# A change to a kernel

A Trainium2 kernel in Tile for eight cores. Each change is traced through the code before it is run; then its result is given, and at the end why.

## The inputs

From the reference program:

~~~python
kernel_name = 'mk_xattn_seq_d1_seqx_r8_1af5b7'
_drawn_inputs = setup_float32
def setup_float32(seed: int=0):
    np.random.seed(seed)
    _w = jnp.asarray
    def _rec_inputs():
        import jax
        import jax.numpy as jnp
        _rk = jax.random.key(0)
        x = -0.0002928 + 1 * jax.random.normal(jax.random.fold_in(_rk, 1), (16, 100, 128), jnp.float32)
        _lenS = 100 - jax.random.randint(jax.random.fold_in(_rk, 7), (16,), 0, max(1, 100 // 4) + 1, jnp.int32)
        _lenS2 = 1444 - jax.random.randint(jax.random.fold_in(_rk, 8), (16,), 0, max(1, 1444 // 4) + 1, jnp.int32)
        _ctx_1024P = jax.random.normal(jax.random.fold_in(_rk, 11), (16, 16, 128), jnp.float32)
        _ctx_1024c = jax.random.dirichlet(jax.random.fold_in(_rk, 511), 0.3 * jnp.ones((16,), jnp.float32), (16, 1444))
        _ctx_1024t = jnp.einsum('bsk,bkd->bsd', _ctx_1024c, _ctx_1024P)
        _ctx_1024t = _ctx_1024t * jax.lax.rsqrt(jnp.mean(jnp.square(_ctx_1024t)) + 1e-12) * 0.953939
        ctx_1024 = -1.39393e-06 + 0.999914 * (_ctx_1024t + 0.3 * jax.random.normal(jax.random.fold_in(_rk, 611), (16, 1444, 128), jnp.float32))
        return (x, ctx_1024)
    x, ctx_1024 = _rec_inputs()
    def _L0_xattn_setup():
        import jax, jax.numpy as jnp
        import numpy as np
        NUM_HEADS = 16
        NEG = jnp.float32(-2 ** 32 + 1)
        key = jax.random.key(0)
        ks = jax.random.split(key, 6)
        B, S, D = (2, 256, 128)
        init = (2.0 / (D + D)) ** 0.5
        return {'queries': jax.random.normal(ks[0], (B, S, D), jnp.float32), 'keys': jax.random.normal(ks[1], (B, S, D), jnp.float32), 'values': jax.random.normal(ks[2], (B, S, D), jnp.float32), 'Wq': jax.random.normal(ks[3], (D, D), jnp.float32) * init, 'bq': jnp.zeros((D,), jnp.float32), 'Wk': jax.random.normal(ks[4], (D, D), jnp.float32) * init, 'bk': jnp.zeros((D,), jnp.float32), 'Wv': jax.random.normal(ks[5], (D, D), jnp.float32) * init, 'bv': jnp.zeros((D,), jnp.float32)}
    _L0_xattn_all = _L0_xattn_setup()
    _L0_xattn_in = {k: v for k, v in _L0_xattn_all.items() if k in ('Wq', 'bq', 'Wk', 'bk', 'Wv', 'bv')}
    del _L0_xattn_all
    return {'x': x, 'ctx_1024': ctx_1024, 'L0_xattn_Wq': _L0_xattn_in['Wq'], 'L0_xattn_bq': _L0_xattn_in['bq'], 'L0_xattn_Wk': _L0_xattn_in['Wk'], 'L0_xattn_bk': _L0_xattn_in['bk'], 'L0_xattn_Wv': _L0_xattn_in['Wv'], 'L0_xattn_bv': _L0_xattn_in['bv']}
def setup_float32(seed=0):
    import zlib
    import numpy as np
    out = dict(_drawn_inputs(seed))
    spreads = {'L0_xattn_bq': (0.0, 0.8), 'L0_xattn_bk': (0.0, 2.0), 'L0_xattn_bv': (0.0, 0.1)}
    factors = {}
    for name, (base, spread) in spreads.items():
        noise = np.random.default_rng([zlib.crc32(name.encode()), seed]).standard_normal(out[name].shape)
        drawn = base * np.exp(spread * noise) if base else spread * noise
        out[name] = jnp.asarray(drawn.astype(out[name].dtype))
    for name, factor in factors.items():
        out[name] = (out[name] * factor).astype(out[name].dtype)
    return out
def setup_inputs():
    return {k: jnp.asarray(v).astype(jnp.bfloat16) for k, v in setup_float32(0).items()}
~~~

## The kernel

This version passes the check below.

~~~python
from contextlib import ExitStack
import concourse.tile as tile
from concourse import mybir, bass
from concourse.libnrt import ArmIdentity, PhysicalAddress, get_dma_mask_from_physical
F32 = mybir.dt.float32
BF16 = mybir.dt.bfloat16
I32 = mybir.dt.int32
ALU = mybir.AluOpType
ACTF = mybir.ActivationFunctionType
AX = mybir.AxisListType
ENG = mybir.EngineType
NB = 2
SQ = 100
SK = 1444
NT = 11
REM = SK - NT * 128
H = 16
DH = 8
SCALE = 1.0 / DH ** 0.5
CH = 3
TP = 6
NP = 16
BOUND = 60.0
NEG = -2.0 ** 32 + 1
ORDER = (
    "wvp xt1 k0.2.4* v0.0.3 s2 k0.4.6* S3 p0.0 t0.6.9 p0.1 t0.9.11 p0.2 p1.0 p1.1 S4 t1.6.9 v0.3.6 p1.2 "
    "s5 p2.0 p2.1 k0.6.9 p2.2 s6 p3.0 s7 p3.1 t1.0.3 p3.2 k0.9.11 p4.0 p4.1 S8 m16 left kl vl p4.2 v0.6.9 p5.0 s9 p5.1 p5.2 p6.0 "
    "p6.1 m0.1 q1 s10 m0.0 p6.2 p7.0 t1.3.6 S11 p7.1 k1.0.3 S12 p7.2 p8.0 m1.3 S13 v0.9.11 p8.1 p8.2 s14 p9.0 "
    "p9.1 p9.2 S15 k1.3.6 p10.0 p10.1 S16 k1.6.9 t1.9.11 S17 v1.3.6 p10.2 S18 qmask p11.0 p11.1 m1.0 s19 p11.2 "
    "p12.0 p12.1 p12.2 v1.0.3 m0.2 p13.0 p13.1 p13.2 s20 p14.0 p14.1 k1.9.11 s21 spread p15.0 p15.1 p15.2 "
    "S22 m0.3 m1.2 p16.0 F0 v1.9.11 S23 p16.1 p16.2 p17.0 p17.1 p17.2 p18.0 p18.1 m1.1 s24 v1.6.9 bounds p18.2 "
    "S25 p19.0 p19.1 p19.2 p20.0 p20.1 s26 p20.2 p21.0 p21.1 p21.2 p22.0 p22.1 p22.2 p23.0 p23.1 s27 p23.2 p24.0 "
    "p24.1 p24.2 bmm p25.0 s28 p25.1 p25.2 flag p26.0 p26.1 p26.2 s29 p27.0 p27.1 F1 p27.2 s30 p28.0 p28.1 p28.2 "
    "p29.0 p29.1 p29.2 p30.0 s31 p31.0 "
)
def input_shard_spec():
    ax = ("core_a", "core_b", "hbm")
    return {"x": (ax, None, None), "ctx_1024": (ax, None, None)}
def kernel(tc, ins, outs):
    nc = tc.nc
    x, ctx = ins["x"], ins["ctx_1024"]
    out = outs[0]
    PSUM = bass.MemoryType.PSUM
    es = ExitStack()
    with es:
        cp = es.enter_context(tc.tile_pool(name="const", bufs=1))
        ps = es.enter_context(tc.tile_pool(name="ps", bufs=2, space=PSUM))
        pa = es.enter_context(tc.tile_pool(name="pa", bufs=1, space=PSUM))
        pr = es.enter_context(tc.tile_pool(name="pr", bufs=1, space=PSUM))
        def sb(name, shape, dt=BF16, **kw):
            return cp.tile(shape, dt, name=name, **kw)
        wq, wk, wv = sb("wq", [128, 128]), sb("wk", [128, 128]), sb("wv", [128, 128])
        bqr = sb("bqr", [128, 128])
        bkc = sb("bkc", [128, 1])
        bvr, bv3, bvp = sb("bvr", [128, 128]), sb("bv3", [128, 3, 129]), sb("bvp", [128, 128])
        xs = sb("xs", [SQ, NB, 128])
        cx = sb("cx", [128, TP, 128])
        cl = sb("cl", [128, NB, 128])
        ctl, ktl = sb("ctl", [128, NB, 128]), sb("ktl", [128, NB, 128])
        ktm = [sb(f"ktm{b}", [128, 18, REM]) for b in range(NB)]
        vlt = sb("vlt", [128, NB, 144])
        vlm = [sb(f"vlm{b}", [128, 6, 27]) for b in range(NB)]
        rowm = sb("rowm", [128, 3])
        qf = [sb(f"qf{b}", [128, SQ]) for b in range(NB)]
        qh = [sb(f"qh{b}", [128, 2, SQ]) for b in range(NB)]
        bk = [sb("bk0", [128, 4 * (NT - TP), 32]), sb("bk1", [128, 4 * NT, 32])]
        ident, ones = sb("ident", [128, 128]), sb("ones", [128, SQ])
        ones1 = sb("ones1", [128, 128])
        fill = sb("fill", [128, 512])
        m4, m18 = sb("m4", [128, 4], F32), sb("m18", [128, 18], F32)
        m16 = m18[:, 0:H]
        m4x = sb("m4x", [128, 4, SQ])
        pch = [sb(f"pch{i}", [128, 4 * CH, 128]) for i in range(NP)]
        wva = sb("wva", [128, 129])
        kb1, kb2 = sb("kb1", [128, 1], F32), sb("kb2", [128, 1], F32)
        xt = sb("xt", [128, NB, SQ])
        qbd = [sb(f"qbd{b}", [128, 4, SQ]) for b in range(NB)]
        qz = [sb(f"qz{b}", [128, H, SQ]) for b in range(NB)]
        ct = [sb(f"ct{b}", [128, NT, 128]) for b in range(NB)]
        kt = [sb(f"kt{b}", [128, NT, 128]) for b in range(NB)]
        vt = [sb(f"vt{b}", [128, NT, 144]) for b in range(NB)]
        pieces = [(0, 0, H), (1, 0, 12), (1, 12, H)]
        rp = [sb(f"rp{i}", [SQ, 8 * (h1 - h0)]) for i, (b, h0, h1) in enumerate(pieces)]
        rx = [sb(f"rx{i}", [SQ, 7, 8 * (h1 - h0)]) for i, (b, h0, h1) in enumerate(pieces)]
        phys_of = {ArmIdentity(k, n=128).logical: k for k in range(128)}
        qm = sb("qm", [SQ, NB], F32)
        kmx = [sb(f"kmx{b}", [128, 5], F32) for b in range(NB)]
        okc = sb("okc", [128, 2 * H + 2])
        thr = sb("thr", [1, 2 * H + 2], F32)
        bad, bads = sb("bad", [1, 16]), sb("bads", [1, 8, 16])
        flag = sb("flag", [1, 1], I32)
        kt3, q3 = sb("kt3", [64, 4, 128]), sb("q3", [64, 4, SQ])
        acc_t = []
        def acc():
            if not acc_t:
                acc_t.append(pa.tile([128, NB, H, 9], F32, name="acc", tag="acc"))
            return acc_t[0]
        acc_started = [False, False]
        setup = []
        acc2_t = []
        def acc2():
            if not acc2_t:
                acc2_t.append(pr.tile([128, 512], F32, name="acc2", tag="prb")[:, 0:36].rearrange("p (h e) -> p h e", e=9))
            return acc2_t[0]
        def load_blocks(eng, b, j0, j1):
            k0 = (TP * 128 if b == 0 else 0)
            for i in range(4):
                eng.dma_start(out=bk[b][32 * i:32 * i + 32, j0:j1, :],
                              in_=ctx[b, k0 + 32 * j0:k0 + 32 * j1, 32 * i:32 * i + 32].rearrange("(j p) e -> p j e", p=32))
        second = [False]
        def prep_bank():
            if second[0]:
                return pa.tile([128, 512], F32, name="prc", tag="acc")
            return pr.tile([128, 512], F32, name="prb", tag="prb")
        def spin(psum, n, count):
            for _ in range(count):
                nc.tensor.matmul(psum[:, 0:n], fill[:, 0:128], fill[:, 0:n], start=True, stop=True)
        def t_op(src, dst, psum, eng):
            n = src.shape[1]
            for t in range(n):
                nc.tensor.transpose(psum[:, t * 128:(t + 1) * 128], src[:, t, :], ident[:])
            v = psum[:, 0:n * 128].rearrange("p (t k) -> p t k", t=n)
            if eng == "act":
                nc.scalar.copy(out=dst, in_=v)
            else:
                nc.vector.tensor_copy(out=dst, in_=v)
        def k_op(b, t0, t1, psum):
            src, dst, n = ct[b][:, t0:t1, :], kt[b][:, t0:t1, :], t1 - t0
            v = psum[:, 0:n * 128].rearrange("p (t k) -> p t k", t=n)
            nc.tensor.matmul(v, wk[:], src, start=True, stop=True)
            nc.vector.tensor_scalar(out=dst, in0=v, scalar1=kb1[:], scalar2=kb2[:], op0=ALU.add, op1=ALU.max)
        def v_op(b, t0, t1):
            n = t1 - t0
            psum = prep_bank()
            v = psum[:, 0:n * 129].rearrange("p (t k) -> p t k", t=n)
            if b == 0:
                nc.tensor.matmul(v, ones1[:], bv3[:, 0:n, :], start=True, stop=False)
            for t in range(n):
                nc.tensor.matmul(v[:, t, :], ct[b][:, t0 + t, :], wva[:], start=b > 0, stop=b > 0 or t == n - 1)
            mk = cp.tile([128, 3], F32, name="mk", bufs=3)
            nc.vector.tensor_scalar(out=mk[:, 0:n], in0=v[:, :, 128], scalar1=0.0, scalar2=None, op0=ALU.not_equal)
            if b:
                vb = cp.tile([128, 3, 128], BF16, name="vb", bufs=2)
                nc.vector.tensor_tensor(out=vb[:, 0:n, :], in0=v[:, :, 0:128],
                                        in1=bvp[:].unsqueeze(1).to_broadcast([128, n, 128]), op=ALU.add)
                v = vb
            nc.vector.scalar_tensor_tensor(out=vt[b][:, t0:t1, 0:128], in0=v[:, 0:n, 0:128], scalar=0.0,
                                           in1=mk[:, 0:n].unsqueeze(2).to_broadcast([128, n, 128]), op0=ALU.max, op1=ALU.mult)
            nc.gpsimd.tensor_copy(out=vt[b][:, t0:t1, 128:144], in_=mk[:, 0:n].unsqueeze(2).to_broadcast([128, n, 16]))
        def left_op():
            t_op(cl, ctl[:], prep_bank()[:].bitcast(BF16), "dve")
        def left_k():
            v = prep_bank()[:, 0:256].rearrange("p (b k) -> p b k", b=NB)
            nc.tensor.matmul(v, wk[:], ctl[:], start=True, stop=True)
            nc.vector.tensor_scalar(out=ktl[:], in0=v, scalar1=kb1[:], scalar2=kb2[:], op0=ALU.add, op1=ALU.max)
            for b in range(NB):
                for i in (0, 9):
                    setup.insert(2 * b + i // 9, lambda b=b, i=i: nc.gpsimd.tensor_tensor(
                        out=ktm[b][:, i:i + 9, :].rearrange("p (i r) k -> p i (r k)", r=3),
                        in0=ktl[:, b, 0:3 * REM].unsqueeze(1).to_broadcast([128, 3, 3 * REM]),
                        in1=m18[:, i:i + 9].unsqueeze(2).to_broadcast([128, 9, REM]).rearrange("p (i r) k -> p i r k", r=3),
                        op=ALU.mult))
        def left_v():
            v = prep_bank()[:, 0:258].rearrange("p (b k) -> p b k", b=NB)
            nc.tensor.matmul(v, ones1[:], bv3[:, 0:NB, :], start=True, stop=False)
            for b in range(NB):
                nc.tensor.matmul(v[:, b, :], ctl[:, b, :], wva[:], start=False, stop=b == NB - 1)
            mk = cp.tile([128, 3], F32, name="mk", bufs=3)
            nc.vector.tensor_scalar(out=mk[:, 0:NB], in0=v[:, :, 128], scalar1=0.0, scalar2=None, op0=ALU.not_equal)
            nc.vector.scalar_tensor_tensor(out=vlt[:, :, 0:128], in0=v[:, :, 0:128], scalar=0.0,
                                           in1=mk[:, 0:NB].unsqueeze(2).to_broadcast([128, NB, 128]), op0=ALU.max, op1=ALU.mult)
            nc.gpsimd.tensor_copy(out=vlt[:, :, 128:144], in_=mk[:, 0:NB].unsqueeze(2).to_broadcast([128, NB, 16]))
            for b in range(NB):
                src = vlt[:, b, :].rearrange("p (e h) -> p h e", h=H)
                nc.gpsimd.tensor_tensor(out=vlm[b][:, 0:5, :].rearrange("p i (r e) -> p i r e", r=3),
                                        in0=src[:, 0:15, :].rearrange("p (i r) e -> p i r e", r=3),
                                        in1=rowm[:].unsqueeze(1).unsqueeze(3).to_broadcast([128, 5, 3, 9]), op=ALU.mult)
                nc.gpsimd.tensor_tensor(out=vlm[b][:, 5, 0:9], in0=src[:, 15, :], in1=rowm[:, 0:1].to_broadcast([128, 9]), op=ALU.mult)
        def t_blocks(b, t0, t1):
            o = 4 * (t0 - (TP if b == 0 else 0))
            nc.vector.transpose(out=ct[b][:, t0:t1, :].rearrange("p t k -> p (t k)"),
                                in_=bk[b][:, o:o + 4 * (t1 - t0), :].rearrange("p j e -> p (j e)"))
        def xT(b, psum):
            nc.tensor.transpose(psum[:, 0:SQ], xs[:, b, :], ident[0:SQ, 0:SQ])
            nc.vector.tensor_copy(out=xt[:, b, :], in_=psum[:, 0:SQ])
        def qproj(b, psum, psum2=None):
            banks = [p[:, 0:SQ] for p in (psum, psum2) if p is not None]
            for p in banks:
                nc.tensor.matmul(p, bqr[:], ones[:], start=True, stop=False)
            for p in banks:
                nc.tensor.matmul(p, wq[:], xt[:, b, :], start=False, stop=True)
            n = 4 if b else 2
            nc.vector.scalar_tensor_tensor(out=qbd[b][:, 0:n, :], in0=psum[:, 0:SQ].unsqueeze(1).to_broadcast([128, n, SQ]),
                                           scalar=0.0, in1=m4x[:, 0:n, :], op0=ALU.max, op1=ALU.mult)
            for j in range(n, 4):
                nc.scalar.activation(out=qbd[b][:, j, :], in_=psum2[:, 0:SQ], func=ACTF.Relu, scale=m4[:, j:j + 1])
            def block(eng, g):
                rs = slice(32 * g, 32 * g + 32)
                return lambda: eng.tensor_copy(out=qz[b][rs, 4 * g:4 * g + 4, :], in_=qbd[b][rs, :, :])
            def half():
                nc.gpsimd.tensor_tensor(out=qh[b][:], in0=qbd[b][:, 0:2, :], in1=qbd[b][:, 2:4, :], op=ALU.add)
            def full():
                nc.gpsimd.tensor_tensor(out=qf[b][:], in0=qh[b][:, 0, :], in1=qh[b][:, 1, :], op=ALU.add)
            setup[:0] = [half, full]
            if b:
                setup[2:2] = [block(nc.gpsimd, g) for g in range(4)]
            else:
                block(nc.gpsimd, 2)()
                block(nc.gpsimd, 3)()
                return [block(nc.vector, 0), block(nc.vector, 1)]
        def split(units):
            return [units[i:i + CH] for i in range(0, len(units), CH)]
        chunks = split([(0, t, g) for t in range(NT) for g in range(4)])
        LEFT = len(chunks)
        chunks += [[(-1, NT, k) for k in range(CH)]]
        chunks += split([(1, t, g) for t in range(NT) for g in range(3)])
        G3 = len(chunks)
        chunks += split([(1, t, 3) for t in range(NT)])
        chunks[-1:] = [chunks[-1][:1], chunks[-1][1:]]
        NC = len(chunks)
        triples = [(b, i) for b in range(NB) for i in range(6)]
        sc_t = {}
        dense = {c: f"S{c}" in ORDER.split() for c in range(NC)}
        def S(c):
            if c == LEFT:
                while setup:
                    setup.pop(0)()
            s = ps.tile([128, CH, 512], F32, name="sc", tag="ps")
            sc_t[c] = s
            for k, (b, t, g) in enumerate(chunks[c]):
                rs = slice(32 * g, 32 * g + 32)
                if c >= G3 and t % 3 < 2:
                    rs = slice(32 * (t % 3), 32 * (t % 3) + 32)
                    nc.tensor.matmul(s[:, k, 0:400], kt3[rs, t // 3, :], q3[rs, :, :], start=True, stop=True,
                                     skip_group_check=True)
                elif c == LEFT:
                    for j in range(4):
                        b, i = triples[4 * k + j]
                        nc.tensor.matmul(s[0:3 * REM, k, SQ * j:SQ * j + SQ], ktm[b][:, 3 * i:3 * i + 3, :], qf[b][:],
                                         start=True, stop=True, skip_group_check=True)
                elif dense[c]:
                    nc.tensor.matmul(s[:, k, 0:400], kt[b][:, t, :], qz[b][:, 4 * g:4 * g + 4, :], start=True, stop=True)
                else:
                    nc.tensor.matmul(s[:, k, 0:400], kt[b][rs, t, :], qbd[b][rs, :, :],
                                     start=True, stop=True, skip_group_check=True)
        def spread():
            for i in range(2):
                nc.sync.dma_start(out=q3[32 * i:32 * i + 32, :, :], in_=qbd[1][96:128, :, :])
                nc.sync.dma_start(out=kt3[32 * i:32 * i + 32, :, :], in_=kt[1][96:128, i:NT:3, :])
        def E(c):
            n = len(chunks[c])
            rows = slice(0, 3 * REM if c == LEFT else 128)
            nc.scalar.activation(
                out=pch[c % NP][rows, 0:4 * n, 0:SQ].rearrange("p (k j) q -> p k j q", k=n),
                in_=sc_t[c][rows, 0:n, 0:400].rearrange("p k (j q) -> p k j q", j=4),
                func=ACTF.Exp, scale=SCALE)
        held = (10, 11)
        def PV(c, k):
            late = c >= G3
            def mm(late, o, p, v, stop=False):
                nc.tensor.matmul(o, p, v, start=not acc_started[late], stop=stop, skip_group_check=True)
                acc_started[late] = True
            def left_mm(idx):
                b, i = triples[idx]
                n = 3 if i < 5 else 1
                o = acc2()[:, 3 * i - 12:3 * i - 12 + n, :] if idx in held else acc()[:, b, 3 * i:3 * i + n, :]
                mm(idx in held, o, pch[LEFT % NP][0:3 * REM, idx, :],
                   vlm[b][0:3 * REM, i, 0:9 * n].rearrange("p (h e) -> p h e", e=9))
            if c == LEFT:
                for idx in range(4 * k, 4 * k + 4):
                    if idx not in held:
                        left_mm(idx)
                return
            if (c, k) == (G3, 0):
                for idx in held:
                    left_mm(idx)
            b, t, g = chunks[c][k]
            for j in range(4):
                mm(late, acc2()[:, j, :] if late else acc()[:, b, 4 * g + j, :], pch[c % NP][:, 4 * k + j, :],
                   vt[b][:, t, 4 * g + j:144:16], stop=b == 1 and t == NT - 1)
        def finish(i):
            b, h0, h1 = pieces[i]
            n = h1 - h0
            o = sb(f"o{i}", [SQ, n, DH], F32)
            r = sb(f"r{i}", [SQ, n], F32)
            src = acc2()[0:SQ] if i == 2 else acc()[0:SQ, b, h0:h1, :]
            nc.vector.reciprocal(out=r[:], in_=src[:, :, 8])
            nc.vector.scalar_tensor_tensor(out=o[:], in0=src[:, :, 0:8], scalar=qm[:, b:b + 1],
                                           in1=r[:].unsqueeze(2).to_broadcast([SQ, n, DH]), op0=ALU.mult, op1=ALU.mult)
            nc.vector.tensor_tensor(out=rp[i][:], in0=o[:].rearrange("p h e -> p (h e)"),
                                    in1=xs[:, b, 8 * h0:8 * h1], op=ALU.add)
        def send(cc, i):
            b, h0, h1 = pieces[i]
            ov = out.rearrange("(r b) q d -> b q r d", b=NB)[b][:, :, 8 * h0:8 * h1]
            if i == 0:
                nc.sync.dma_start(out=ov[:, 0, :], in_=rp[i][:])
            for arm in tc.SwitchCoreId([ENG.Pool, ENG.SP], n=128):
                rank, chip = arm.logical % 8, arm.logical - arm.logical % 8
                if rank:
                    dst = phys_of[chip]
                    to = PhysicalAddress.from_phys(dst)
                    cc.remote_dma(rx[i][:, rank - 1, :], rp[i][:], remote_sem=cc.sems[i], pid=to.pnc, routing_id=to.rid,
                                  dma_engine_mask=get_dma_mask_from_physical(int(arm), dst))
                else:
                    if i == 0:
                        cc.wait_entry_barrier(synchronizes=[])
                    inc = sum(bin(get_dma_mask_from_physical(phys_of[chip + r], int(arm))).count("1") for r in range(1, 8))
                    cc.wait_inc(cc.sems[i], inc, acquire=[rx[i][:]])
                    nc.sync.dma_start(out=ov[:, 1:8, :], in_=rx[i][:])
            if i:
                nc.gpsimd.dma_start(out=ov[:, 0, :], in_=rp[i][:])
        def kmax(b, i, t0, t1):
            src = ktl[:, b, 0:REM] if t0 == NT else kt[b][:, t0:t1, :].rearrange("p t k -> p (t k)")
            nc.vector.tensor_reduce(out=kmx[b][:, i:i + 1], in_=src, axis=AX.X, op=ALU.max)
        def guard_flag(cc):
            bank = prep_bank()
            nc.tensor.matmul(bank[0:SQ, 0:2 * H + 2], ones[:], okc[:], start=True, stop=True)
            lt = sb("lt", [1, 2 * H + 2], F32)
            nc.vector.tensor_tensor(out=lt[:], in0=bank[0:1, 0:2 * H + 2], in1=thr[:], op=ALU.is_lt)
            nc.vector.tensor_reduce(out=bad[:, 0:1], in_=lt[:], axis=AX.X, op=ALU.max)
            return cc.remote_dma_broadcast_einops(bads[:], bad[:], remote_sem=cc.sems[3], repeat="R p f -> S p R f")
        def guard_all(cc, inc):
            cc.wait_inc(cc.sems[3], inc, acquire=[bads[:]])
            nc.vector.tensor_reduce(out=flag[:], in_=bads[:].rearrange("p r f -> p (r f)"), axis=AX.X, op=ALU.max)
        am_t = {}
        def recompute():
            res = sb("res", [SQ, NB, 128])
            every = [sb(f"every{b}", [SQ, 8, 128]) for b in range(NB)]
            cs, qs = sb("cs", [128, NB, SK]), sb("qs", [128, NB, H, SQ])
            kraw, vraw = sb("kraw", [128, SK]), sb("vraw", [128, NT + 1, 128])
            m01, mneg = sb("m01", [SQ, SK], F32), sb("mneg", [SQ, SK], F32)
            sm = sb("sm", [SQ, SK], F32)
            pm = sb("pm", [SQ, SK])
            pt = sb("pt", [128, NT + 1, SQ])
            mx, sm1 = sb("mx", [SQ, 1], F32), sb("sm1", [SQ, 1], F32)
            bkf = sb("bkf", [128, 1], F32)
            nc.vector.tensor_copy(out=bkf[:], in_=bkc[:])
            nc.vector.memset(vraw[:, NT, :], 0.0)
            for b in range(NB):
                nc.vector.tensor_copy(out=cs[:, b, 0:NT * 128], in_=ct[b][:, 0:NT, :].rearrange("p t k -> p (t k)"))
                nc.vector.tensor_copy(out=cs[:, b, NT * 128:SK], in_=ctl[:, b, 0:REM])
                nc.vector.tensor_copy(out=qs[:, b, :, :], in_=qz[b][:])
            with tc.For_i(0, NB, 1) as b:
                c = cs[:, bass.ds(b, 1), :].squeeze(1)
                for o in range(0, SK, 512):
                    n = min(512, SK - o)
                    bank = prep_bank()
                    nc.tensor.matmul(bank[:, 0:n], wk[:], c[:, o:o + n], start=True, stop=True)
                    nc.vector.tensor_scalar(out=kraw[:, o:o + n], in0=bank[:, 0:n], scalar1=bkf[:], scalar2=0.0,
                                            op0=ALU.add, op1=ALU.max)
                    bank = prep_bank()
                    nc.tensor.matmul(bank[0:SQ, 0:n], ones[:, 0:SQ], c[:, o:o + n], start=True, stop=True)
                    nc.vector.tensor_scalar(out=m01[:, o:o + n], in0=bank[0:SQ, 0:n], scalar1=0.0, scalar2=None,
                                            op0=ALU.not_equal)
                nc.vector.tensor_scalar(out=mneg[:], in0=m01[:], scalar1=-NEG, scalar2=NEG, op0=ALU.mult, op1=ALU.add)
                for t0, t1, n in ((0, 4, 128), (4, 8, 128), (8, NT, 128), (NT, NT + 1, REM)):
                    bank = prep_bank()
                    for t in range(t0, t1):
                        o = bank[0:n, 128 * (t - t0):128 * (t - t0) + 128]
                        nc.tensor.matmul(o, ones1[:, 0:n], bv3[:, 0, 0:128], start=True, stop=False, skip_group_check=True)
                        nc.tensor.matmul(o, c[:, 128 * t:128 * t + n], wva[:, 0:128], start=False, stop=True,
                                         skip_group_check=True)
                    w = t1 - t0
                    nc.vector.tensor_scalar(out=vraw[0:n, t0:t1, :], in0=bank[0:n, 0:128 * w].rearrange("p (t d) -> p t d", t=w),
                                            scalar1=0.0, scalar2=None, op0=ALU.max)
                with tc.For_i(0, H, 1) as h:
                    s = ps.tile([128, CH, 512], F32, name="rs", tag="ps")
                    sf = s[:].rearrange("p k f -> p (k f)")
                    qh = qs[:, bass.ds(b, 1), bass.ds(h, 1), :].squeeze(1).squeeze(1)
                    for o in range(0, SK, 512):
                        n = min(512, SK - o)
                        nc.tensor.matmul(sf[0:SQ, o:o + n], qh, kraw[:, o:o + n], start=True, stop=True)
                    nc.vector.tensor_tensor(out=sm[:], in0=sf[0:SQ, 0:SK], in1=m01[:], op=ALU.mult)
                    nc.vector.tensor_tensor(out=sm[:], in0=sm[:], in1=mneg[:], op=ALU.add)
                    nc.vector.tensor_reduce(out=mx[:], in_=sm[:], axis=AX.X, op=ALU.max)
                    nc.vector.tensor_scalar(out=mx[:], in0=mx[:], scalar1=-SCALE, scalar2=None, op0=ALU.mult)
                    nc.scalar.activation(out=pm[:], in_=sm[:], func=ACTF.Exp, scale=SCALE, bias=mx[:], accum_out=sm1[:])
                    tp = ps.tile([128, CH, 512], F32, name="rt", tag="ps")
                    tpv = tp[:].rearrange("p k f -> p (k f)").bitcast(BF16).rearrange("p (t q) -> p t q", q=128)
                    for t in range(NT + 1):
                        n = 128 if t < NT else REM
                        nc.tensor.transpose(tpv[0:n, t, 0:SQ], pm[:, t * 128:t * 128 + n], ident[0:SQ, 0:SQ])
                    nc.vector.tensor_copy(out=pt[:, 0:NT, :], in_=tpv[:, 0:NT, 0:SQ])
                    nc.vector.tensor_copy(out=pt[0:REM, NT, :], in_=tpv[0:REM, NT, 0:SQ])
                    po = prep_bank()
                    for t in range(NT + 1):
                        n = 128 if t < NT else REM
                        nc.tensor.matmul(po[0:SQ, 0:DH], pt[0:n, t, :],
                                         vraw[0:n, t, :].rearrange("p (e h) -> p e h", h=H)[:, :, bass.ds(h, 1)].squeeze(2),
                                         start=t == 0, stop=t == NT)
                    nc.vector.reciprocal(out=sm1[:], in_=sm1[:])
                    nc.vector.tensor_tensor(out=sm1[:], in0=sm1[:], in1=qm[:, bass.ds(b, 1)], op=ALU.mult)
                    hv = [t[:].rearrange("q b (h e) -> q b h e", e=DH)[:, bass.ds(b, 1), bass.ds(h, 1), :].squeeze(1).squeeze(1)
                          for t in (res, xs)]
                    nc.vector.scalar_tensor_tensor(out=hv[0], in0=po[0:SQ, 0:DH], scalar=sm1[:], in1=hv[1],
                                                   op0=ALU.mult, op1=ALU.add)
            with tc.collective(replica_groups=[list(range(8))], shared_outs=[every[0][:], every[1][:]], sems=2) as cc:
                for b in range(NB):
                    inc = cc.remote_dma_broadcast_einops(every[b][:], res[:, b, :], remote_sem=cc.sems[b],
                                                         repeat="R p f -> S p R f")
                    cc.wait_inc(cc.sems[b], inc, acquire=[every[b][:]])
                    nc.sync.dma_start(out=out.rearrange("(r b) q d -> b q r d", b=NB)[b], in_=every[b][:])
        with tc.manual_schedule(engines={ENG.PE, ENG.Activation, ENG.DVE, ENG.Pool}):
            cxv = ctx[0, 0:TP * 128, :].rearrange("(p t) d -> p t d", t=TP)
            nc.scalar.dma_start(out=cx[:, 0:2, :], in_=cxv[:, 0:2, :])
            nc.sync.dma_start(out=xs[:], in_=x.rearrange("b q d -> q b d"))
            nc.sync.dma_start(out=wq[:], in_=ins["L0_xattn_Wq"][:, :])
            nc.sync.dma_start(out=wk[:], in_=ins["L0_xattn_Wk"][:, :])
            nc.sync.dma_start(out=cx[:, 2:TP, :], in_=cxv[:, 2:TP, :])
            nc.sync.dma_start(out=wv[:], in_=ins["L0_xattn_Wv"][:, :])
            load_blocks(nc.sync, 0, 0, 4 * (NT - TP))
            load_blocks(nc.sync, 1, 0, 4 * NT)
            nc.vector.memset(bqr[:], 0.0)
            nc.vector.memset(ident[:], 0.0)
            nc.vector.memset(fill[:], 0.0)
            nc.gpsimd.dma_start(out=bqr[0:1, :], in_=ins["L0_xattn_bq"][:].unsqueeze(0))
            nc.gpsimd.dma_start(out=bkc[:], in_=ins["L0_xattn_bk"][:].unsqueeze(1))
            nc.gpsimd.affine_select(out=ident[:], in_=ident[:], compare_op=ALU.not_equal, fill=1.0,
                                    base=0, pattern=[[-1, 128]], channel_multiplier=1)
            nc.gpsimd.dma_start(out=bvr[:], in_=ins["L0_xattn_bv"][:].partition_broadcast(128))
            nc.vector.memset(ones[:], 1.0)
            nc.vector.memset(cl[:], 0.0)
            nc.vector.memset(wva[:, 128:129], 1.0)
            nc.vector.memset(qz[0][:], 0.0)
            nc.vector.memset(pch[0][:, :, SQ:128], 0.0)
            nc.vector.memset(pch[1][:, :, SQ:128], 0.0)
            nc.vector.tensor_reduce(out=m4[:], in_=ident[:].rearrange("p (g j e) -> p j g e", j=4, e=8), axis=AX.XY, op=ALU.add)
            nc.vector.tensor_copy(out=m4x[:], in_=m4[:].unsqueeze(2).to_broadcast([128, 4, SQ]))
            nc.gpsimd.memset(bv3[:], 0.0)
            nc.gpsimd.memset(ones1[:], 0.0)
            nc.gpsimd.memset(ones1[0:1, :], 1.0)
            for t in range(3):
                nc.gpsimd.tensor_copy(out=bv3[0:1, t, 0:128].rearrange("p (e h) -> p e h", e=8),
                                      in_=bvr[0:1, :].rearrange("p (h e) -> p e h", e=8))
            B = ps.tile([128, CH, 512], F32, name="preB", tag="ps")
            A = ps.tile([128, CH, 512], F32, name="preA", tag="ps")
            C = pa.tile([128, 512], F32, name="preC", tag="acc")
            D = prep_bank()
            spin(C, 512, 3)
            spin(C, 128, 3)
            xT(0, D[:].bitcast(BF16))
            spin(C, 128, 3)
            t_op(cx[:, 0:1, :], ct[0][:, 0:1, :], B[:, 0, :].bitcast(BF16), "act")
            nc.vector.tensor_scalar(out=kb1[:], in0=bkc[:], scalar1=0.0, scalar2=None, op0=ALU.min)
            nc.vector.tensor_scalar(out=kb2[:], in0=bkc[:], scalar1=0.0, scalar2=-1.0, op0=ALU.max, op1=ALU.mult)
            more_q = qproj(0, C, A[:, 1, :])
            spin(D[:, 256:384], 128, 1)
            b1 = B[:, 1, :].bitcast(BF16)[:, 0:128]
            nc.tensor.transpose(b1, cx[:, 1, :], ident[:])
            k_op(0, 0, 1, D)
            spin(B[:, 2, :], 128, 1)
            nc.scalar.copy(out=ct[0][:, 1, :], in_=b1)
            t_op(cx[:, 2:4, :], ct[0][:, 2:4, :], A[:, 2, :].bitcast(BF16), "act")
            S(0)
            k_op(0, 1, 2, C)
            t_op(cx[:, 4:6, :], ct[0][:, 4:6, :], D[:].bitcast(BF16), "dve")
            S(1)
            for f in more_q:
                f()
            for i in range(2, 5):
                nc.gpsimd.memset(pch[i][:, :, SQ:128], 0.0)
            nc.gpsimd.memset(m18[:, H:18], 0.0)
            nc.gpsimd.memset(rowm[:], 1.0)
            for op, base in ((1, 0), (-1, REM - 1)):
                nc.gpsimd.affine_select(out=rowm[:], in_=rowm[:], compare_op=ALU.is_ge, fill=0.0, base=base,
                                        pattern=[[-op * REM, 3]], channel_multiplier=op)
            def pool_jobs():
                for i in range(5, NP):
                    yield lambda i=i: nc.gpsimd.memset(pch[i][:, :, SQ:128], 0.0)
                    if i == 6:
                        yield lambda: nc.gpsimd.memset(qz[1][:], 0.0)
                for b in range(NB):
                    yield lambda b=b: nc.gpsimd.tensor_scalar(out=kmx[b][:, 4:5], in0=bkc[:], scalar1=0.0, scalar2=None, op0=ALU.max)
                yield lambda: nc.gpsimd.tensor_copy(out=bvp[:].rearrange("p (e h) -> p e h", e=8),
                                                    in_=bvr[:].rearrange("p (h e) -> p e h", e=8))
                yield lambda: nc.gpsimd.memset(okc[:], 1.0)
                yield lambda: nc.gpsimd.memset(thr[:, 0:2 * H], 127.5)
                yield lambda: nc.gpsimd.memset(thr[:, 2 * H:2 * H + 2], 0.5)
                yield lambda: nc.gpsimd.memset(bad[:], 0.0)
            setup.extend(pool_jobs())
            def qmask():
                bank = prep_bank()
                for b in range(NB):
                    nc.tensor.matmul(bank[0:SQ, b:b + 1], xt[:, b, :], ones[:, 0:1], start=True, stop=True)
                nc.vector.tensor_scalar(out=qm[:], in0=bank[0:SQ, 0:NB], scalar1=0.0, scalar2=None, op0=ALU.not_equal)
            def wvp():
                nc.vector.tensor_copy(out=wva[:, 0:128].rearrange("p (e h) -> p e h", e=8),
                                      in_=wv[:].rearrange("p (h e) -> p e h", e=8))
            def bounds():
                for b in range(NB):
                    a = sb(f"ka{b}", [128, 1], F32)
                    am_t[b] = sb(f"kam{b}", [128, H])
                    nc.vector.tensor_reduce(out=a[:], in_=kmx[b][:], axis=AX.X, op=ALU.max)
                    nc.vector.tensor_scalar(out=am_t[b][:], in0=m16, scalar1=a[:], scalar2=None, op0=ALU.mult)
                    nc.vector.tensor_reduce(out=okc[:, 2 * H + b:2 * H + b + 1], in_=vt[b][:, :, 128], axis=AX.X, op=ALU.max)
            def bound_mm():
                bank = prep_bank()
                for b in range(NB):
                    nc.tensor.matmul(bank[0:SQ, H * b:H * b + H], qf[b][:], am_t[b][:], start=True, stop=True)
                nc.vector.tensor_scalar(out=okc[0:SQ, 0:2 * H], in0=bank[0:SQ, 0:2 * H], scalar1=BOUND / SCALE, scalar2=None,
                                        op0=ALU.is_le)
            def m16_op():
                nc.vector.tensor_reduce(out=m16, in_=ident[:].rearrange("p (h e) -> p h e", e=8), axis=AX.X, op=ALU.add)
            def finish_send(i):
                finish(i)
                send(cc, i)
            inc = []
            MT = (0, 4, 8, NT, NT + 1)
            jobs = dict(wvp=wvp, left=left_op, kl=left_k, vl=left_v, qmask=qmask, m16=m16_op, bounds=bounds, bmm=bound_mm, flag=lambda: inc.append(guard_flag(cc)),
                        spread=spread, xt1=lambda: xT(1, prep_bank()[:].bitcast(BF16)), q1=lambda: qproj(1, prep_bank()[:]))
            by_kind = dict(k=lambda b, t0, t1: k_op(b, t0, t1, prep_bank()), v=v_op, t=t_blocks,
                           m=lambda b, i: kmax(b, i, MT[i], MT[i + 1]), p=PV, F=finish_send)
            with tc.collective(replica_groups=[list(range(8))], shared_outs=[*(r[:] for r in rx), bads[:]], sems=4) as cc:
                E(0)
                E(1)
                for tok in ORDER.split():
                    second[0] = tok[-1] == "*"
                    name = tok.rstrip("*")
                    if name in jobs:
                        jobs[name]()
                    elif name[0] in "sS":
                        S(int(name[1:]))
                        E(int(name[1:]))
                        for f in setup[:2]:
                            setup.pop(0)()
                    else:
                        by_kind[name[0]](*map(int, name[1:].split(".")))
                finish(2)
                guard_all(cc, inc[0])
                send(cc, 2)
            unsafe = nc.values_load(flag[0:1, 0:1], min_val=0, max_val=1)
        with tc.If(unsafe > 0):
            recompute()
~~~

## The check

Each version is built for the chip and then run in the instruction-level simulator with its race detector on. The run must end, and the outputs must be finite and agree with the reference within bounds. A version can fail by a data race, a semaphore race, a deadlock, NaN or inf, wrong values, a read of memory that it has not written, or a refusal by the build. The simulator fills memory that was never written with NaN and refuses most reads of bytes that still belong to an earlier tile. Tile gives a tile its slot at its first write; tiles of one tag take their slots in the order in which the code first writes them, while other ready work may be reordered; a deadlock over slots is found when the kernel is built. The race detector takes semaphore waits and drains, with what follows from them, as order. Queue order serves between TensorE's matmuls and transposes, except in the row-tile case below; on another engine it does not order a compute instruction's write after an earlier compute instruction's read, whatever the distance. It also counts as data races, when nothing orders them, two engines on one PSUM bank and 32-partition quadrant, reads included; two matmuls from different row tiles of one tiling mode into one bank and quadrant; and two Pool instructions in which different Q7 cores both read or both write the same 16 partitions, the cores being counted from each operand's start partition. A wait on an engine's compute instruction covers its earlier compute instructions. Most reads of SBUF or PSUM bytes last written under another tensor's name are refused, padding included.

## Change 1, to the kernel above

~~~diff
--- before.py
+++ after.py
@@ -23,15 +23,15 @@
 BOUND = 60.0
 NEG = -2.0 ** 32 + 1
 ORDER = (
-    "wvp xt1 k0.2.4* v0.0.3 s2 k0.4.6* S3 p0.0 t0.6.9 p0.1 t0.9.11 p0.2 p1.0 p1.1 S4 t1.6.9 v0.3.6 p1.2 "
-    "s5 p2.0 p2.1 k0.6.9 p2.2 s6 p3.0 s7 p3.1 t1.0.3 p3.2 k0.9.11 p4.0 p4.1 S8 m16 left kl vl p4.2 v0.6.9 p5.0 s9 p5.1 p5.2 p6.0 "
-    "p6.1 m0.1 q1 s10 m0.0 p6.2 p7.0 t1.3.6 S11 p7.1 k1.0.3 S12 p7.2 p8.0 m1.3 S13 v0.9.11 p8.1 p8.2 s14 p9.0 "
-    "p9.1 p9.2 S15 k1.3.6 p10.0 p10.1 S16 k1.6.9 t1.9.11 S17 v1.3.6 p10.2 S18 qmask p11.0 p11.1 m1.0 s19 p11.2 "
-    "p12.0 p12.1 p12.2 v1.0.3 m0.2 p13.0 p13.1 p13.2 s20 p14.0 p14.1 k1.9.11 s21 spread p15.0 p15.1 p15.2 "
-    "S22 m0.3 m1.2 p16.0 F0 v1.9.11 S23 p16.1 p16.2 p17.0 p17.1 p17.2 p18.0 p18.1 m1.1 s24 v1.6.9 bounds p18.2 "
-    "S25 p19.0 p19.1 p19.2 p20.0 p20.1 s26 p20.2 p21.0 p21.1 p21.2 p22.0 p22.1 p22.2 p23.0 p23.1 s27 p23.2 p24.0 "
-    "p24.1 p24.2 bmm p25.0 s28 p25.1 p25.2 flag p26.0 p26.1 p26.2 s29 p27.0 p27.1 F1 p27.2 s30 p28.0 p28.1 p28.2 "
-    "p29.0 p29.1 p29.2 p30.0 s31 p31.0 "
+    "wvp k0.2.4* v0.0.3 s2 xt1* S3 k0.4.6 v0.3.6* t0.6.9 S4 p0.0 left p0.1 s5 p0.2 t1.9.11 k0.6.9 t0.9.11 S6 vl "
+    "p1.0 p1.1 p1.2 p2.0 s7 t1.0.3 p2.1 kl S8 p2.2 q1 p3.0 p3.1 s9 t1.6.9 p3.2 k0.9.11 S10 p4.0 p4.1 p4.2 p5.0 "
+    "v0.6.9 s11 m1.3 p5.1 p5.2 p6.0 s12 p6.1 k1.0.3 p6.2 p7.0 m0.3 p7.1 S13 p7.2 t1.3.6 v1.0.3 p8.0 p8.1 p8.2 S14 "
+    "p9.0 p9.1 v1.3.6 S15 p9.2 s16 p10.0 p10.1 p10.2 p11.0 k1.3.6 m0.0 S17 v0.9.11 p11.1 s18 p11.2 p12.0 m0.1 "
+    "k1.6.9 p12.1 p12.2 p13.0 s19 p13.1 k1.9.11 S20 p13.2 p14.0 p14.1 m1.0 p15.0 spread m1.2 p15.1 p15.2 m1.1 s21 "
+    "p16.0 p16.1 p16.2 v1.6.9 S22 p17.0 p17.1 p17.2 m0.2 p18.0 m16 qmask s23 p18.1 p18.2 p19.0 p19.1 S24 F0 "
+    "v1.9.11 p19.2 p20.0 p20.1 p20.2 p21.0 p21.1 s25 p21.2 p22.0 p22.1 p22.2 S26 p23.0 p23.1 p23.2 bounds p24.0 "
+    "s27 p24.1 p24.2 p25.0 bmm p25.1 p25.2 s28 flag s29 p26.0 p26.1 p26.2 p27.0 p27.1 F1 p27.2 p28.0 p28.1 p28.2 "
+    "s30 s31 p29.0 p29.1 p29.2 p30.0 p31.0 "
 )
 def input_shard_spec():
     ax = ("core_a", "core_b", "hbm")
~~~

### Trace

1. The diff has one hunk, the string `ORDER`. It alters the token sequence that runs between `E(1)` and `finish(2)`.
 - `*` marks move: `k0.2.4*`, `xt1*` and `v0.3.6*` now use the `acc` tag, while `k0.4.6` uses `prb`.
 - The jobs `left`, `vl`, `kl`, `q1`, `m16`, `qmask`, `bounds`, `spread`, `bmm` and `flag` move. They touch `ctl`, `vlm`, `ktm`, `m18`, `qm`, `okc`, `kt3` and `q3`.
 - Upper and lower case of the `S` tokens changes, so `dense` changes and with it the choice of `qz` or `qbd`.
 - The places where `setup` is popped shift against the other tokens. No tile, shape, pool or semaphore is added.

2. Chunk numbers. For b=0, 44 units give chunks 0 to 14, so `LEFT` = 15. Then 33 units give 16 to 26, and `G3` = 27. The 11 units with g=3 give 27, 28, 29, 30 and, by the split, 31. Tokens 2 to 31 all occur in the new string, once each.

3. PSUM tags. Do the `*` tokens clash with `acc`? `acc()` is first written at `p0.0`, which follows `S4`. The last `*` token is `v0.3.6*`, before `S4`, so `prc` tiles precede `acc` in the slot. Does any `prep_bank()` on `prb` follow `acc2`? `acc2` is first written at `p27.0`, through `if (c, k) == (G3, 0)`. `bmm` stands before `p25.1` and `flag` before `s29`. Nothing after `p27.0` takes `prb` until `finish(2)`. No slot cycle follows from the hunk.

4. Keys and values against their readers. `S3` needs t=2, and `k0.2.4*` is earlier. `s5` needs t=3 and 4, and `k0.4.6` is earlier. `S8` needs t=6, and `k0.6.9` stands before `S6`. `s12` needs t=9, and `k0.9.11` stands before `S10`. For b=1, chunk 16+t needs tile t: `s19` has `k1.3.6` before `S17`, `s22`'s counterpart `S22` has `k1.6.9` before `s19`, and `s25` has `k1.9.11` before `S20`. For values, `p8.0` needs t=6 and `v0.6.9` precedes `s11`; `p12.0` needs t=9 and `v0.9.11` precedes `p11.1`; `p22.0` has `v1.6.9` before `S22`. These close.

5. `pch` has 16 buffers. `E(16)` overwrites `pch[0]` after `p0.2`. `E(31)` writes slices 0 to 3 of `pch[15]`, whose slices 10 and 11 the held triples still read at `p27.0`. `p27.0` stands before `s30 s31`, so the held reads come first in program order, and they share no bytes with that write. This closes.

6. The `setup` list, by hand. `qproj(0, ...)` puts in `[half, full]`, and `setup.extend(pool_jobs())` adds pch5, pch6, the memset of `qz[1]`, pch7 to pch15, two `kmx` jobs, `bvp`, `okc`, two `thr` jobs and `bad`, 21 in all. Each S token runs two jobs after `E`:
 - `s2`: half, full. `S3`: pch5, pch6. `S4`: `qz[1]`, pch7. `s5`: pch8, pch9. `S6`: pch10, pch11. `s7`: pch12, pch13.
 - `kl` then inserts four `ktm` jobs at indices 0 to 3, so `S8` runs the two for b=0.
 - `q1` inserts six jobs at the front: `s9` half and full, `S10` and `s11` the four blocks, `s12` the two `ktm` jobs for b=1, `S13` pch14 and pch15, `S14` the two `kmx` jobs.
 - `S15` empties the list first, through `while setup: setup.pop(0)()`: `bvp`, `okc`, `thr`, `thr`, `bad`.
 The pad memset of each `pch[i]` precedes its `PV` reads: pch14 is done at `S13` and `p14.0` comes after `S20`.

7. What do the `ktm` jobs read at `S8`? The job is `in1=m18[:, i:i + 9]...` with i = 0 and 9, that is, columns 0 to 17 of `m18`. Who writes `m18`? `nc.gpsimd.memset(m18[:, H:18], 0.0)` writes columns 16 and 17. Columns 0 to 15 are the view `m16 = m18[:, 0:H]`, and their one writer is `m16_op`, with `nc.vector.tensor_reduce(out=m16, ...)`. In the old string `m16` came before `kl`. In the new one it comes in `p18.0 m16 qmask s23`, long after `S8`.

8. Could something rescue that read? `manual_schedule` covers Pool and DVE, and the dependence tracking follows the order in which the code emits instructions, so a later write becomes a write-after-read and is never hoisted before it. The job popped after `E(8)` is a Pool `tensor_tensor` on `m18[:, 0:9]`, all nine columns never written. The job with i=9 reads columns 9 to 15 unwritten as well. The b=1 jobs repeat this at `s12`. These columns are still unwritten at the reads, so the fault is certain on every schedule.

9. A second place of the same kind: `v1.0.3` stands after `S13` and `v1.3.6` before `S15`. `v_op` with b=1 reads `in1=bvp[:].unsqueeze(1)...`. From step 6, `bvp` gets its only write in the flush at the start of `S(15)`. Both reads precede it, on a tile with no write at all. In the old string the first b=1 value token was `v1.3.6` after `S17`, after the flush. This is also a read of unwritten memory, met later in program order than step 7.

10. The remaining moved jobs. `vl` reads `ctl` from `left`, which is earlier, and `rowm`, written before `ORDER`. `q1` reads `xt[:, 1]` from `xt1*`, earlier. The `qz[1]` memset at `S4` precedes the blocks. `spread` follows `k1.9.11`. `qmask` precedes `F0`. `bounds` follows `m16`, the eight `m` tokens and `v1.9.11`. These close.

11. Weighing. Slots, accumulators and chunk buffers hold. The Pool multiplies at `S8` read sixteen columns of `m18` that no instruction has yet written, and `v1.0.3` reads an unwritten `bvp`. The first is certain and comes earliest in program order. NaN in the scores would be its consequence if the read itself were let through, but the read is what fails first. The forecast is a read of memory never written.

Verdict before the run: it reads memory that it has not written, or goes out of bounds (chance of passing: 2 in 100).

### Result

The version read memory that it had not written, or went out of bounds.

~~~text
concourse.bass_interp.WorkerFailure: Worker process crashed during simulation: 1 (exit code 1), 2 (exit code 1), 3 (exit code 1), 4 (exit code 1), 5 (exit code 1), 6 (exit code 1), 7 (exit code 1), 8 (exit code 1)
Worker 1 raised RuntimeError: Attempt to read data for sbuf tensor m18_136 (id: 36) accessed memory that's uninitialized
(The other workers' errors are in this exception's `raised`, and on stderr.)
~~~

## Trying a fix

Step 7 found this: m18_136 in the message is the tile `m18`, unwritten when the `kl` multiplies read it at `S8`. The repair puts `m16` before `kl`. Step 9's same slip is mended by yielding the `bvp` copy earlier, keeping the `v1` tokens in place.

~~~diff
--- before.py
+++ after.py
@@ -25,9 +25,9 @@
 ORDER = (
     "wvp k0.2.4* v0.0.3 s2 xt1* S3 k0.4.6 v0.3.6* t0.6.9 S4 p0.0 left p0.1 s5 p0.2 t1.9.11 k0.6.9 t0.9.11 S6 vl "
-    "p1.0 p1.1 p1.2 p2.0 s7 t1.0.3 p2.1 kl S8 p2.2 q1 p3.0 p3.1 s9 t1.6.9 p3.2 k0.9.11 S10 p4.0 p4.1 p4.2 p5.0 "
+    "p1.0 p1.1 p1.2 p2.0 s7 t1.0.3 p2.1 m16 kl S8 p2.2 q1 p3.0 p3.1 s9 t1.6.9 p3.2 k0.9.11 S10 p4.0 p4.1 p4.2 p5.0 "
     "v0.6.9 s11 m1.3 p5.1 p5.2 p6.0 s12 p6.1 k1.0.3 p6.2 p7.0 m0.3 p7.1 S13 p7.2 t1.3.6 v1.0.3 p8.0 p8.1 p8.2 S14 "
     "p9.0 p9.1 v1.3.6 S15 p9.2 s16 p10.0 p10.1 p10.2 p11.0 k1.3.6 m0.0 S17 v0.9.11 p11.1 s18 p11.2 p12.0 m0.1 "
     "k1.6.9 p12.1 p12.2 p13.0 s19 p13.1 k1.9.11 S20 p13.2 p14.0 p14.1 m1.0 p15.0 spread m1.2 p15.1 p15.2 m1.1 s21 "
-    "p16.0 p16.1 p16.2 v1.6.9 S22 p17.0 p17.1 p17.2 m0.2 p18.0 m16 qmask s23 p18.1 p18.2 p19.0 p19.1 S24 F0 "
+    "p16.0 p16.1 p16.2 v1.6.9 S22 p17.0 p17.1 p17.2 m0.2 p18.0 qmask s23 p18.1 p18.2 p19.0 p19.1 S24 F0 "
     "v1.9.11 p19.2 p20.0 p20.1 p20.2 p21.0 p21.1 s25 p21.2 p22.0 p22.1 p22.2 S26 p23.0 p23.1 p23.2 bounds p24.0 "
     "s27 p24.1 p24.2 p25.0 bmm p25.1 p25.2 s28 flag s29 p26.0 p26.1 p26.2 p27.0 p27.1 F1 p27.2 p28.0 p28.1 p28.2 "
@@ -470,8 +470,8 @@
                     if i == 6:
                         yield lambda: nc.gpsimd.memset(qz[1][:], 0.0)
+                        yield lambda: nc.gpsimd.tensor_copy(out=bvp[:].rearrange("p (e h) -> p e h", e=8),
+                                                            in_=bvr[:].rearrange("p (h e) -> p e h", e=8))
                 for b in range(NB):
                     yield lambda b=b: nc.gpsimd.tensor_scalar(out=kmx[b][:, 4:5], in0=bkc[:], scalar1=0.0, scalar2=None, op0=ALU.max)
-                yield lambda: nc.gpsimd.tensor_copy(out=bvp[:].rearrange("p (e h) -> p e h", e=8),
-                                                    in_=bvr[:].rearrange("p (h e) -> p e h", e=8))
                 yield lambda: nc.gpsimd.memset(okc[:], 1.0)
                 yield lambda: nc.gpsimd.memset(thr[:, 0:2 * H], 127.5)
~~~

`m16` now fills columns 0 to 15 before the first multiply, and `bvp` is written at `S4`, ahead of `v1.0.3`. The inserted job shifts the later ones by one: `pch[13]` and `pch[14]` are padded at `S13`, `pch[15]` at `S14`, all before their reads, and `S15` flushes the rest. No tile or slot is added. The remaining risk is a second fault in the moved stream that the early stop hid, though recounting its dependences found none. Chance of passing: 86 in 100.

The patched version passed the check.

The run confirms that neither unwritten read remains in the patched version, which was not run on a chip. "unwritten" is too wide in the cause: columns 16 and 17 of `m18` had been written. The patch cures the fault; it gives up only the late place of `m16` and the late `bvp` job. The `bvp` hunk was not tested alone. By the code, the same two-line copy beside the other Pool setup before the stream would also do.

## Why change 1 failed

The deciding rule, that a Pool `tensor_tensor` may not read SBUF bytes never written, is the check's. Before the change `m16` stood before `kl`, and `v1.3.6`, the first b=1 value token, followed the flush at `S15`; nothing else protected these reads. On a chip (not run) the code would multiply `ktl` by whatever the memory held; as printed, `cl` is only ever zeroed, so `ktl` is zero and those scores would stay zero unless that memory held NaN or inf.

The trace in hindsight. Step 7 decided it, and step 6's recount of the list (2 + 19 = 21 jobs) put the reads at `S8` and `s12`.

Step 1 is false where it says "`k0.2.4*`, `xt1*` and `v0.3.6*` now use the `acc` tag": `k0.2.4*` carried its mark in the old string too; only the other two gained it.

The second fault of step 9 holds by the code; the failing run stopped without showing it. The patched version lacks it, as the `bvp` copy now runs at `S4`.

Step 8's ordering claim rests on Tile's dependence tracking; the error agrees with it.

To carry over. When an order string is rearranged, list for each moved job the tiles it writes and find their first readers, including reads deferred through a job list, whose pop position must be counted by hand; check views such as `m16` of `m18` as part of the larger tile.
